# A change to a kernel

A Trainium2 kernel in raw Bass. Each change is traced through the code before it is run; then its result is given, and at the end why.

## The inputs

From the reference program:

~~~python
kernel_name = 'mk_dlrm_tower_d1_rec_r8_0fd68d'
~~~

The reference program's inputs, by name, type and shape:

~~~text
dense_ctx: float32 [512, 16]
ids: int32 [512, 32]
tbl_0: float32 [1000, 64]
tbl_1: float32 [1000, 64]
tbl_2: float32 [1000, 64]
tbl_3: float32 [12500, 64]
tbl_4: float32 [125000, 64]
tbl_5: float32 [12500, 64]
tbl_6: float32 [12500, 64]
tbl_7: float32 [1250, 64]
tbl_8: float32 [12500, 64]
tbl_9: float32 [12500, 64]
tbl_10: float32 [12500, 64]
tbl_11: float32 [12500, 64]
tbl_12: float32 [12500, 64]
tbl_13: float32 [12500, 64]
tbl_14: float32 [125000, 64]
tbl_15: float32 [1000, 64]
tbl_16: float32 [1000, 64]
tbl_17: float32 [12500, 64]
tbl_18: float32 [1250, 64]
tbl_19: float32 [12500, 64]
tbl_20: float32 [1250, 64]
tbl_21: float32 [12500, 64]
tbl_22: float32 [12500, 64]
tbl_23: float32 [1250, 64]
tbl_24: float32 [12500, 64]
tbl_25: float32 [1000, 64]
tbl_26: float32 [1000, 64]
tbl_27: float32 [1000, 64]
tbl_28: float32 [1000, 64]
tbl_29: float32 [1000, 64]
tbl_30: float32 [12500, 64]
tbl_31: float32 [12500, 64]
W_top1: float32 [512, 512]
b_top1: float32 [512]
W_top2: float32 [512, 256]
b_top2: float32 [256]
W_top3: float32 [256, 1]
L0_rec_kernel: float32 [64, 496, 64]
~~~

## The kernel

This version passes the check below.

~~~python
import concourse.bass as bass
from concourse import mybir
from contextlib import ExitStack
F32 = mybir.dt.float32
I32 = mybir.dt.int32
MULT = mybir.AluOpType.mult
ADD = mybir.AluOpType.add
IS_EQUAL = mybir.AluOpType.is_equal
NOT_EQUAL = mybir.AluOpType.not_equal
COPY = mybir.ActivationFunctionType.Copy
RELU = mybir.ActivationFunctionType.Relu
P = 128
FEATURES, EMB, BATCH = 32, 64, 512
BTILES = BATCH // P
COUPLES = FEATURES // 2
TABLE_ROWS = (1000, 1000, 1000, 12500, 125000, 12500, 12500, 1250, 12500, 12500, 12500, 12500, 12500, 12500,
              125000, 1000, 1000, 12500, 1250, 12500, 1250, 12500, 12500, 1250, 12500, 1000, 1000, 1000, 1000,
              1000, 12500, 12500)
HOT = (0, 1, 3)
GATHERED = tuple(c for c in range(COUPLES) if c not in HOT)
HOT_ROWS = 1000
HOT_CHUNKS = 8
HOT_PARTS = HOT_ROWS // HOT_CHUNKS
HOT_SPRAYED = HOT_PARTS // 16 * 16
HOT_FEATURES = [n for n in range(FEATURES) if TABLE_ROWS[n] == HOT_ROWS][:2 * len(HOT)]
COLD_FEATURES = [n for n in range(FEATURES) if n not in HOT_FEATURES]
ORDER = [HOT_FEATURES[2 * HOT.index(c) + h] if c in HOT else COLD_FEATURES[2 * GATHERED.index(c) + h]
         for c in range(COUPLES) for h in range(2)]
UNIT = 4
UNITS = {7: (0,), 8: (0,), 9: (0,), 10: (0,), 11: (0,), 12: (0,), 13: (0,), 14: (0,)}
UNIT_NUMBER = {(c, n): u for u, (c, n) in enumerate((c, n) for c in sorted(UNITS) for n in UNITS[c])}
UNIT_PAIRS = 4 * UNIT
def steps_of(c):
    units = UNITS.get(c, ())
    taken = [GATHERED[n + i] for n in units for i in range(UNIT)]
    rows = [(c, m) for m in range(c) if m not in taken] + ([(c, None)] if c % 2 else [])
    turned = [(c, n, b) for n in units for b in range(BTILES)]
    both, put = [], 0
    for i, step in enumerate(rows):
        both.append(step)
        while put * len(rows) < (i + 1) * len(turned):
            both.append(turned[put])
            put += 1
    return both
STEPS = [step for c in range(COUPLES) for step in steps_of(c)]
NSTEPS = len(STEPS)
FIRST_STEP = [min((g for g, step in enumerate(STEPS) if step[0] == k), default=0) for k in range(COUPLES)]
IS_UNIT = [len(step) == 3 for step in STEPS]
NUMBER = [sum(IS_UNIT[g] == IS_UNIT[k] for k in range(g)) for g in range(NSTEPS)]
ROW_STEPS = [step for step in STEPS if len(step) == 2]
UNIT_STEPS = [step for step in STEPS if len(step) == 3]
K_AT, UNIT_AT, K_STEPS = {}, {}, []
for _step in STEPS:
    if len(_step) == 2:
        K_AT[_step] = len(K_STEPS)
        K_STEPS.append(_step)
    elif _step[:2] not in UNIT_AT:
        UNIT_AT[_step[:2]] = len(K_STEPS)
        K_STEPS += [(_step[0], GATHERED[_step[1] + _i]) for _i in range(UNIT)]
CHUNK = 8
CHUNKS = len(K_STEPS) // CHUNK
GROUP = 4
GROUPS = len(ROW_STEPS) // GROUP
BLOCK_ROUNDS = 16
BLOCKS = 4
ROW_BLOCKS = BLOCKS - 1
BLOCK_GROUPS = GROUPS // ROW_BLOCKS
STRIP = 32
PAIRS = FEATURES * (FEATURES - 1) // 2
DENSE = 16
H1, H2 = 512, 256
H1T, H2T = H1 // P, H2 // P
PROD_SLOTS = 8
TURNED_SLOTS = 4
BIL_SLOTS = 3
HOT_SLOTS = 8
HOT_AT = CHUNKS - HOT_SLOTS
COPY_EARLY = 0
def arrival_step(c):
    if c < 3:
        return 0
    if c == 3:
        return 3
    return FIRST_STEP[c] - (1 if c < 10 else 3)
def z_row(r, t, h):
    return r // 2 // BLOCK_ROUNDS, STRIP * (2 * (r % 2) + t) + 2 * (r // 2 % BLOCK_ROUNDS) + h
TURN_Z_AT = NSTEPS - 4
READY_BLOCKS = tuple(g for g in range(BLOCKS) if g != ROW_BLOCKS - 1)
ACT_ORDER = sorted([(arrival_step(c) - COPY_EARLY, "copy", c) for c in range(COUPLES)]
                   + [(g, "reduce", NUMBER[g]) for g in range(NSTEPS) if IS_UNIT[g]])
ACT_ORDER = [item[1:] for item in ACT_ORDER]
def build(nc, ids, ids_hot, tables, kpairs, dense_rows, w1, b1, w2, b2, w3, out):
    arrivals_at = {}
    for c in range(COUPLES):
        arrivals_at.setdefault(arrival_step(c), []).append(c)
    ctx = ExitStack()
    with ctx:
        def sb(name, shape, dt=F32):
            return ctx.enter_context(nc.sbuf_tensor(name, shape, dt))
        def sem(name):
            return ctx.enter_context(nc.semaphore(name))
        ids_sb = sb("ids_sb", [P, BTILES, FEATURES], I32)
        x_rows = sb("x_rows", [P, BTILES, len(GATHERED), 2 * EMB])
        hot_row = sb("hot_row", [P, HOT_CHUNKS])
        ident = sb("ident", [P, P])
        x_t = sb("x_t", [P, COUPLES, BATCH])
        k_sb = sb("k_sb", [P, CHUNKS, CHUNK * P])
        prod = sb("prod", [P, PROD_SLOTS, 2, BATCH])
        turned = sb("turned", [P, TURNED_SLOTS, 2, UNIT * 2 * EMB])
        pick = sb("pick", [P, 2 * STRIP - 2])
        late = sb("late", [P, 3, BLOCKS, BATCH])
        z_t = late[:, 0, :, :]
        dense_sb = late[:, 1, 0:ROW_BLOCKS, :]
        z_turned = late[:, 1, ROW_BLOCKS, :].rearrange("p (b n) -> p b n", n=P)
        w1_sb = late[:, 2, :, :]
        b1_sb = sb("b1_sb", [P, H1T])
        w2_sb = sb("w2_sb", [P, H1T, H2])
        b2_sb = sb("b2_sb", [P, H2T])
        w3_sb = sb("w3_sb", [P, H2T, STRIP])
        y_sb = sb("y_sb", [P, P])
        early = late[:, :, :, :].rearrange("p a b n -> p (a b) n")
        hot_ids = early[:, 0:2 * len(HOT), :].bitcast(I32)
        hot_table = early[:, 2 * len(HOT):4 * len(HOT), :].rearrange("p f (c e) -> p f c e", e=EMB)
        k_flat = k_sb[:, :, :].rearrange("p q n -> p (q n)")
        one_hot = k_sb[:, HOT_AT:CHUNKS, :].rearrange("p s (f b) -> p s f b", f=2)
        h2_t = prod[:, 0, :, :]
        h1_t = prod[:, 1:3, :, :].rearrange("p a b n -> p (a b) n")
        bil = ctx.enter_context(nc.psum_tensor("bil", [P, BIL_SLOTS, 2, BATCH], F32))
        z_ps = ctx.enter_context(nc.psum_tensor("z_ps", [P, BATCH], F32))
        t_ps = ctx.enter_context(nc.psum_tensor("t_ps", [P, BATCH], F32))
        ids_in = sem("ids_in")
        dense_in = [sem(f"dense_in{g}") for g in range(ROW_BLOCKS)]
        weights_in = sem("weights_in")
        zeroed = sem("zeroed")
        pick_zeroed = sem("pick_zeroed")
        ident_ready = sem("ident_ready")
        pick_ready = sem("pick_ready")
        gathered = [sem(f"gathered{n}") for n in range(len(GATHERED))]
        rows_numbered = sem("rows_numbered")
        hot_ids_in = [sem(f"hot_ids_in{n}") for n in range(len(HOT))]
        hot_table_in = [sem(f"hot_table_in{n}") for n in range(len(HOT))]
        hot_made = sem("hot_made")
        hot_used = sem("hot_used")
        x_made = sem("x_made")
        x_ready = sem("x_ready")
        k_in = [sem(f"k_in{q}") for q in range(CHUNKS)]
        bil_done = sem("bil_done")
        prod_done = sem("prod_done")
        turned_done = sem("turned_done")
        reduced = sem("reduced")
        z_rows_made = sem("z_rows_made")
        z_rows_copied = sem("z_rows_copied")
        summed = sem("summed")
        z_copied = sem("z_copied")
        h1_sum = sem("h1_sum")
        h1_ready = sem("h1_ready")
        h2_sum = sem("h2_sum")
        h2_ready = sem("h2_ready")
        y_sum = sem("y_sum")
        y_ready = sem("y_ready")
        y_out = sem("y_out")
        block = ctx.enter_context(nc.Block())
        @block.gpsimd
        def _(pool):
            pool.wait_ge(zeroed, 1)
            nc.gpsimd.affine_select(out=ident[:, :], in_=ident[:, :], compare_op=NOT_EQUAL, fill=1.0,
                                    base=0, pattern=[[-1, P]], channel_multiplier=1).then_inc(ident_ready, 1)
            nc.gpsimd.iota(hot_row[:, :], pattern=[[1, HOT_CHUNKS]], base=0,
                           channel_multiplier=HOT_CHUNKS,
                           allow_small_or_imprecise_dtypes=True).then_inc(rows_numbered, 1)
            pool.wait_ge(ids_in, 16)
            for n, k in enumerate(GATHERED):
                for half in range(2):
                    for c in range(BTILES):
                        nc.gpsimd.indirect_dma_start(
                            x_rows[:, c, n, half * EMB:(half + 1) * EMB], None, tables[2 * k + half],
                            bass.IndirectOffsetOnAxis(ap=ids_sb[:, c, 2 * k + half:2 * k + half + 1], axis=0),
                        ).then_inc(gathered[n], 16)
        @block.sync
        def _(sp):
            sp.dma_start(ids_sb[:, :, :], ids).then_inc(ids_in, 16)
            def load_hot(n):
                sp.dma_start(hot_ids[:, 2 * n:2 * n + 2, :],
                             ids_hot[n:n + 1, :, :].broadcast_to([P, 2, BATCH])).then_inc(hot_ids_in[n], 16)
            def load_k(q):
                sp.dma_start(k_sb[:, q, :], kpairs[q, :, :]).then_inc(k_in[q], 16)
            load_hot(0)
            load_hot(1)
            load_k(0)
            load_hot(2)
            for q in range(1, HOT_AT):
                load_k(q)
            sp.wait_ge(hot_used, HOT_CHUNKS * len(HOT))
            for q in range(HOT_AT, CHUNKS):
                load_k(q)
                if q < HOT_AT + ROW_BLOCKS:
                    g = q - HOT_AT
                    sp.dma_start(dense_sb[:, g, :], dense_rows[:, g, :]).then_inc(dense_in[g], 16)
                elif q >= HOT_AT + BLOCKS:
                    g = q - HOT_AT - BLOCKS
                    sp.dma_start(w1_sb[:, g, :], w1[:, g, :]).then_inc(weights_in, 16)
                    sp.dma_start(w2_sb[:, g, :], w2[:, g, :]).then_inc(weights_in, 16)
            for dst, src in ((b1_sb[:, :], b1), (b2_sb[:, :], b2), (w3_sb[:, :, :], w3)):
                sp.dma_start(dst, src).then_inc(weights_in, 16)
            sp.wait_ge(y_ready, 1)
            sp.dma_start(out, y_sb[0:P:STRIP, :]).then_inc(y_out, 16)
            sp.wait_ge(y_out, 16)
        @block.scalar
        def _(act):
            for n in range(len(HOT)):
                for h in range(2):
                    rows = tables[2 * HOT[n] + h].rearrange("(p c) e -> p c e", c=HOT_CHUNKS)
                    for first, last in ((0, HOT_SPRAYED), (HOT_SPRAYED, HOT_PARTS)):
                        act.dma_start(hot_table[first:last, 2 * n + h, :, :],
                                      rows[first:last, :, :]).then_inc(hot_table_in[n], 16)
            def copy_x(c):
                if c in HOT:
                    act.wait_ge(hot_used, HOT_CHUNKS * (HOT.index(c) + 1))
                else:
                    act.wait_ge(x_made, GATHERED.index(c) + 1)
                nc.scalar.activation(x_t[:, c, :], t_ps[:, :], COPY).then_inc(x_ready, 1)
            def reduce(u):
                c, n, b = UNIT_STEPS[u]
                act.wait_ge(turned_done, u + 1)
                first = UNIT_PAIRS * UNIT_NUMBER[c, n]
                for i in range(UNIT_PAIRS):
                    t, k = divmod(i, 2 * UNIT)
                    products = turned[:, u % TURNED_SLOTS, t, k * EMB:(k + 1) * EMB]
                    last = nc.scalar.activation(products, products, COPY,
                                                accum_out=z_turned[:, b, first + i:first + i + 1])
                last.then_inc(reduced, 1)
            for kind, i in ACT_ORDER:
                if kind == "copy":
                    copy_x(i)
                else:
                    reduce(i)
            act.wait_ge(z_rows_made, 1)
            nc.scalar.activation(z_t[:, ROW_BLOCKS, :], t_ps[:, :], COPY).then_inc(z_rows_copied, 1)
            act.wait_ge(weights_in, 16 * (2 * BLOCKS + 3))
            for n in range(H1T):
                act.wait_ge(h1_sum, n + 1)
                nc.scalar.activation(h1_t[:, n, :], bil[:, n // 2, n % 2, :], RELU,
                                     bias=b1_sb[:, n:n + 1]).then_inc(h1_ready, 1)
            for n in range(H2T):
                act.wait_ge(h2_sum, n + 1)
                nc.scalar.activation(h2_t[:, n, :], bil[:, 2, n, :], RELU,
                                     bias=b2_sb[:, n:n + 1]).then_inc(h2_ready, 1)
            act.wait_ge(y_sum, 1)
            nc.scalar.activation(y_sb[:, :], t_ps[:, 0:P], COPY).then_inc(y_ready, 1)
        @block.vector
        def _(dve):
            nc.vector.memset(ident[:, :], 0.0).then_inc(zeroed, 1)
            nc.vector.memset(pick[:, :], 0.0).then_inc(pick_zeroed, 1)
            dve.wait_ge(pick_zeroed, 1)
            nc.vector.memset(pick[0:EMB, STRIP - 2:STRIP - 1], 1.0)
            nc.vector.memset(pick[EMB:P, STRIP - 1:STRIP], 1.0).then_inc(pick_ready, 1)
            def match(n):
                dve.wait_ge(hot_ids_in[n], 16)
                for c in range(HOT_CHUNKS):
                    made = n * HOT_CHUNKS + c
                    if made >= HOT_SLOTS:
                        dve.wait_ge(hot_used, made - HOT_SLOTS + 1)
                    nc.vector.tensor_scalar(one_hot[0:HOT_PARTS, made % HOT_SLOTS, :, :],
                                            hot_ids[0:HOT_PARTS, 2 * n:2 * n + 2, :],
                                            hot_row[0:HOT_PARTS, c:c + 1], None, IS_EQUAL).then_inc(hot_made, 1)
            def multiply(g):
                dve.wait_ge(bil_done, g + 1)
                k = NUMBER[g]
                if IS_UNIT[g]:
                    c, n, b = STEPS[g]
                    if k >= TURNED_SLOTS:
                        dve.wait_ge(reduced, k - TURNED_SLOTS + 1)
                    x = x_rows[:, b:b + 1, n:n + UNIT, :].rearrange("p a c e -> p a (c e)").broadcast_to(
                        [P, 2, UNIT * 2 * EMB])
                    nc.vector.tensor_tensor(turned[:, k % TURNED_SLOTS, :, :], bil[:, g % BIL_SLOTS, :, :],
                                            x, MULT).then_inc(turned_done, 1)
                    return
                c, m = STEPS[g]
                if k >= PROD_SLOTS:
                    dve.wait_ge(summed, (k - PROD_SLOTS) // GROUP + 1)
                if m is None:
                    x = x_t[:, c - 1:c + 1, :]
                else:
                    x = x_t[:, m:m + 1, :].broadcast_to([P, 2, BATCH])
                nc.vector.tensor_tensor(prod[:, k % PROD_SLOTS, :, :], bil[:, g % BIL_SLOTS, :, :],
                                        x, MULT).then_inc(prod_done, 1)
            def finish_block(g):
                dve.wait_ge(summed, BLOCK_GROUPS * (g + 1))
                dve.wait_ge(dense_in[g], 16)
                nc.vector.tensor_tensor(z_t[:, g, :], z_ps[:, :], dense_sb[:, g, :], ADD).then_inc(z_copied, 1)
            dve.wait_ge(rows_numbered, 1)
            for n in range(len(HOT)):
                match(n)
            for g in range(NSTEPS):
                k = NUMBER[g]
                if not IS_UNIT[g] and k % (GROUP * BLOCK_GROUPS) == GROUP + 1 and k > GROUP + 1:
                    finish_block(k // (GROUP * BLOCK_GROUPS) - 1)
                multiply(g)
            finish_block(ROW_BLOCKS - 1)
        @block.tensor
        def _(pe):
            def look_up(c):
                n = HOT.index(c)
                pe.wait_ge(hot_table_in[n], 64)
                if c >= 1:
                    pe.wait_ge(x_ready, c)
                for q in range(HOT_CHUNKS):
                    made = n * HOT_CHUNKS + q
                    pe.wait_ge(hot_made, made + 1)
                    for h in range(2):
                        last = nc.tensor.matmul(
                            t_ps[h * EMB:(h + 1) * EMB, :], hot_table[0:HOT_PARTS, 2 * n + h, q, :],
                            one_hot[0:HOT_PARTS, made % HOT_SLOTS, h, :],
                            start=(q == 0), stop=(q == HOT_CHUNKS - 1), tile_position=(0, h * EMB))
                    last.then_inc(hot_used, 1)
            def transpose(c):
                n = GATHERED.index(c)
                pe.wait_ge(gathered[n], 16 * 2 * BTILES)
                if c >= 1:
                    pe.wait_ge(x_ready, c)
                for b in range(BTILES):
                    last = nc.tensor.transpose(t_ps[:, b * P:(b + 1) * P], x_rows[:, b, n, :], ident[:, :])
                last.then_inc(x_made, 1)
            def arrive(c):
                if c in HOT:
                    look_up(c)
                else:
                    transpose(c)
            def wait_slot(g):
                if g >= BIL_SLOTS:
                    if IS_UNIT[g - BIL_SLOTS]:
                        pe.wait_ge(turned_done, NUMBER[g - BIL_SLOTS] + 1)
                    else:
                        pe.wait_ge(prod_done, NUMBER[g - BIL_SLOTS] + 1)
            def wait_weights(at):
                if at not in weights_waited:
                    weights_waited.add(at)
                    pe.wait_ge(k_in[at], 16)
            def contract(g):
                if g == FIRST_STEP[STEPS[g][0]]:
                    pe.wait_ge(x_ready, STEPS[g][0] + 1)
                wait_slot(g)
                if IS_UNIT[g]:
                    c, n, b = STEPS[g]
                    at = UNIT_AT[c, n]
                    wait_weights(at // CHUNK)
                    wait_weights((at + UNIT - 1) // CHUNK)
                    for t in range(2):
                        rows = slice(t * EMB, (t + 1) * EMB)
                        last = nc.tensor.matmul(
                            bil[:, g % BIL_SLOTS, t, :], x_t[rows, c, b * P:(b + 1) * P],
                            k_flat[rows, at * P:(at + UNIT) * P], start=True, stop=True, tile_position=(t * EMB, 0))
                    last.then_inc(bil_done, 1)
                    return
                c, m = STEPS[g]
                at = K_AT[c, m]
                wait_weights(at // CHUNK)
                for t in range(2):
                    rows = slice(t * EMB, (t + 1) * EMB)
                    moving = c - 1 if m is None and t == 0 else c
                    last = nc.tensor.matmul(
                        bil[:, g % BIL_SLOTS, t, :], k_flat[rows, at * P:(at + 1) * P],
                        x_t[rows, moving, :], start=True, stop=True, tile_position=(t * EMB, 0))
                last.then_inc(bil_done, 1)
            def sum_group(q):
                pe.wait_ge(prod_done, GROUP * (q + 1))
                if q % BLOCK_GROUPS == 0 and q > 0:
                    pe.wait_ge(z_copied, q // BLOCK_GROUPS)
                for k in range(GROUP * q, GROUP * (q + 1)):
                    s = k // 2 % BLOCK_ROUNDS
                    for t in range(2):
                        strip = 2 * (k % 2) + t
                        last = nc.tensor.matmul(
                            z_ps[strip * STRIP:(strip + 1) * STRIP, :],
                            pick[:, STRIP - 2 - 2 * s:2 * STRIP - 2 - 2 * s],
                            prod[:, k % PROD_SLOTS, t, :],
                            start=(s == 0), stop=(s == BLOCK_ROUNDS - 1), tile_position=(0, strip * STRIP))
                last.then_inc(summed, 1)
            weights_waited = set()
            pe.wait_ge(ident_ready, 1)
            pe.wait_ge(pick_ready, 1)
            for g in range(NSTEPS):
                for c in arrivals_at.get(g, []):
                    arrive(c)
                if g == TURN_Z_AT:
                    pe.wait_ge(reduced, len(UNIT_STEPS))
                    pe.wait_ge(x_ready, COUPLES)
                    for b in range(BTILES):
                        last = nc.tensor.transpose(t_ps[:, b * P:(b + 1) * P], z_turned[:, b, :], ident[:, :])
                    last.then_inc(z_rows_made, 1)
                contract(g)
                if not IS_UNIT[g] and NUMBER[g] % GROUP == GROUP - 1 and NUMBER[g] >= GROUP:
                    sum_group(NUMBER[g] // GROUP - 1)
            def sum_ready_blocks(n):
                for g in READY_BLOCKS:
                    nc.tensor.matmul(bil[:, n // 2, n % 2, :], w1_sb[:, g, n * P:(n + 1) * P], z_t[:, g, :],
                                     start=(g == 0), stop=False)
            pe.wait_ge(weights_in, 16 * (2 * BLOCKS + 3))
            pe.wait_ge(z_copied, ROW_BLOCKS - 1)
            pe.wait_ge(z_rows_copied, 1)
            pe.wait_ge(prod_done, len(ROW_STEPS) - 1)
            pe.wait_ge(turned_done, len(UNIT_STEPS))
            sum_ready_blocks(0)
            sum_ready_blocks(1)
            sum_group(GROUPS - 1)
            sum_ready_blocks(2)
            sum_ready_blocks(3)
            pe.wait_ge(z_copied, ROW_BLOCKS)
            for n in range(H1T):
                nc.tensor.matmul(bil[:, n // 2, n % 2, :], w1_sb[:, ROW_BLOCKS - 1, n * P:(n + 1) * P],
                                 z_t[:, ROW_BLOCKS - 1, :], start=False, stop=True).then_inc(h1_sum, 1)
            for n, m in ((0, 0), (1, 0), (0, 1), (2, 0), (1, 1), (3, 0), (2, 1), (3, 1)):
                if m == 0:
                    pe.wait_ge(h1_ready, n + 1)
                last = nc.tensor.matmul(bil[:, 2, m, :], w2_sb[:, n, m * P:(m + 1) * P], h1_t[:, n, :],
                                        start=(n == 0), stop=(n == H1T - 1))
                if n == H1T - 1:
                    last.then_inc(h2_sum, 1)
            for m in range(H2T):
                pe.wait_ge(h2_ready, m + 1)
                for c in range(BTILES):
                    last = nc.tensor.matmul(
                        t_ps[c * STRIP:(c + 1) * STRIP, 0:P], w3_sb[:, m, :], h2_t[:, m, c * P:(c + 1) * P],
                        start=(m == 0), stop=(m == H2T - 1), tile_position=(0, c * STRIP))
            last.then_inc(y_sum, 1)
def kernel(**inputs):
    import numpy as np
    import concourse.bacc as bacc
    from concourse.bass_utils import run_bass_kernel_spmd
    first, second = np.triu_indices(FEATURES, k=1)
    number = {(int(i), int(j)): n for n, (i, j) in enumerate(zip(first, second))}
    def pair(step, t, h):
        c, m = step
        if m is not None:
            return ORDER[2 * c + t], ORDER[2 * m + h]
        if h == t:
            return None
        return ORDER[2 * (c - 1 + t) + t], ORDER[2 * (c - 1 + t) + h]
    weight = np.asarray(inputs["L0_rec_kernel"])
    both = np.concatenate([weight.transpose(1, 0, 2), weight.transpose(1, 2, 0),
                           np.zeros((1, EMB, EMB), weight.dtype)])
    chosen = np.full((len(K_STEPS), 2, 2), 2 * PAIRS)
    row_of = np.full((BLOCKS, P), PAIRS)
    dense_of = np.full((ROW_BLOCKS, P), DENSE)
    for at, step in enumerate(K_STEPS):
        for t in range(2):
            for h in range(2):
                features = pair(step, t, h)
                if features is not None:
                    b, a = features
                    chosen[at, t, h] = number[min(a, b), max(a, b)] + PAIRS * (b < a)
    empty = 0
    for r, step in enumerate(ROW_STEPS):
        for t in range(2):
            for h in range(2):
                at = z_row(r, t, h)
                features = pair(step, t, h)
                if features is None:
                    row_of[at], dense_of[at] = PAIRS + empty, empty
                    empty += 1
                else:
                    row_of[at] = number[min(features), max(features)]
    for (c, n), u in UNIT_NUMBER.items():
        for i in range(UNIT_PAIRS):
            t, k = divmod(i, 2 * UNIT)
            features = pair((c, GATHERED[n + k // 2]), t, k % 2)
            row_of[ROW_BLOCKS, UNIT_PAIRS * u + i] = number[min(features), max(features)]
    kpairs = both[chosen].transpose(0, 1, 3, 2, 4).reshape(CHUNKS, CHUNK, P, P).transpose(0, 2, 1, 3).reshape(
        CHUNKS, P, CHUNK * P)
    w1 = np.asarray(inputs["W_top1"])
    w1_rows = w1[row_of]
    dense = np.asarray(inputs["dense_ctx"]).T
    dense_rows = np.concatenate([dense, np.zeros((1, BATCH), dense.dtype)], axis=0)[dense_of]
    w3 = np.zeros((P, H2T, STRIP), w1.dtype)
    w3[:, :, 0] = np.asarray(inputs["W_top3"]).reshape(H2T, P).T
    ids = np.asarray(inputs["ids"])[:, ORDER]
    hot_columns = [2 * c + h for c in HOT for h in range(2)]
    arrays = {
        "ids": ids.reshape(BTILES, P, FEATURES).transpose(1, 0, 2),
        "ids_hot": ids[:, hot_columns].T.reshape(len(HOT), 2, BATCH),
        **{f"tbl_{n}": np.asarray(inputs[f"tbl_{n}"]) for n in range(FEATURES)},
        "kpairs": kpairs,
        "dense_rows": dense_rows.transpose(1, 0, 2),
        "w1": w1_rows.transpose(1, 0, 2),
        "b1": np.asarray(inputs["b_top1"]).reshape(H1T, P).T,
        "w2": np.asarray(inputs["W_top2"]).reshape(H1T, P, H2).transpose(1, 0, 2),
        "b2": np.asarray(inputs["b_top2"]).reshape(H2T, P).T,
        "w3": w3,
    }
    nc = bacc.Bacc("TRN2", target_bir_lowering=False, num_devices=1)
    aps = {}
    for name in list(arrays):
        array = np.ascontiguousarray(arrays.pop(name))
        arrays[name + "_dram"] = array
        aps[name] = nc.dram_tensor(name + "_dram", array.shape, mybir.dt.from_np(array.dtype),
                                   kind="ExternalInput").ap()
    out = nc.dram_tensor("out_dram", (BATCH, 1), F32, kind="ExternalOutput").ap()
    build(nc, aps["ids"], aps["ids_hot"], [aps[f"tbl_{n}"] for n in ORDER], aps["kpairs"], aps["dense_rows"],
          aps["w1"], aps["b1"], aps["w2"], aps["b2"], aps["w3"], out.rearrange("(c b) o -> c (b o)", b=P))
    result = run_bass_kernel_spmd(nc, [arrays], core_ids=[0])
    return result.results[0]["out_dram"]
~~~

## The check

Each version is built for the chip and then run in the instruction-level simulator with its race detector on. The run must end, and the outputs must be finite and agree with the reference within bounds. A version can fail by a data race, a semaphore race, a deadlock, NaN or inf, wrong values, a read of memory that it has not written, or a refusal by the build. The simulator fills memory that was never written with NaN and refuses most reads of bytes that still belong to an earlier tile.

## Change 1, to the kernel above

~~~diff
--- before.py
+++ after.py
@@ -27,22 +27,28 @@
 ORDER = [HOT_FEATURES[2 * HOT.index(c) + h] if c in HOT else COLD_FEATURES[2 * GATHERED.index(c) + h]
          for c in range(COUPLES) for h in range(2)]
 UNIT = 4
-UNITS = {7: (0,), 8: (0,), 9: (0,), 10: (0,), 11: (0,), 12: (0,), 13: (0,), 14: (0,)}
+UNITS = {8: (0,), 9: (0,), 10: (0,), 11: (0, 4), 12: (0, 4), 13: (0, 4), 14: (0, 4), 15: (4,)}
 UNIT_NUMBER = {(c, n): u for u, (c, n) in enumerate((c, n) for c in sorted(UNITS) for n in UNITS[c])}
 UNIT_PAIRS = 4 * UNIT
+HELD = {13: 4, 14: 4}
 def steps_of(c):
     units = UNITS.get(c, ())
     taken = [GATHERED[n + i] for n in units for i in range(UNIT)]
     rows = [(c, m) for m in range(c) if m not in taken] + ([(c, None)] if c % 2 else [])
+    held = rows[:HELD.get(c, 0)]
+    rows = rows[len(held):]
     turned = [(c, n, b) for n in units for b in range(BTILES)]
+    if not rows:
+        return turned, held
     both, put = [], 0
     for i, step in enumerate(rows):
         both.append(step)
         while put * len(rows) < (i + 1) * len(turned):
             both.append(turned[put])
             put += 1
-    return both
-STEPS = [step for c in range(COUPLES) for step in steps_of(c)]
+    return both, held
+STEPS = [step for c in range(COUPLES) for step in steps_of(c)[0]] + [
+    step for c in range(COUPLES) for step in steps_of(c)[1]]
 NSTEPS = len(STEPS)
 FIRST_STEP = [min((g for g, step in enumerate(STEPS) if step[0] == k), default=0) for k in range(COUPLES)]
 IS_UNIT = [len(step) == 3 for step in STEPS]
@@ -61,21 +67,23 @@
 CHUNKS = len(K_STEPS) // CHUNK
 GROUP = 4
 GROUPS = len(ROW_STEPS) // GROUP
-BLOCK_ROUNDS = 16
 BLOCKS = 4
-ROW_BLOCKS = BLOCKS - 1
-BLOCK_GROUPS = GROUPS // ROW_BLOCKS
+ROUNDS = (16, 16, 8, 0)
+ROW_BLOCKS = 3
+UNITS_BLOCK = 3
+ROUND_AT = tuple(sum(ROUNDS[:g]) for g in range(BLOCKS + 1))
+LAST_GROUP = tuple(ROUND_AT[g + 1] // 2 - 1 for g in range(ROW_BLOCKS))
+BLOCK_UNITS = 8
 STRIP = 32
 PAIRS = FEATURES * (FEATURES - 1) // 2
 DENSE = 16
 H1, H2 = 512, 256
 H1T, H2T = H1 // P, H2 // P
 PROD_SLOTS = 8
-TURNED_SLOTS = 4
+TURNED_SLOTS = 5
 BIL_SLOTS = 3
 HOT_SLOTS = 8
 HOT_AT = CHUNKS - HOT_SLOTS
-COPY_EARLY = 0
 def arrival_step(c):
     if c < 3:
         return 0
@@ -83,11 +91,22 @@
         return 3
     return FIRST_STEP[c] - (1 if c < 10 else 3)
 def z_row(r, t, h):
-    return r // 2 // BLOCK_ROUNDS, STRIP * (2 * (r % 2) + t) + 2 * (r // 2 % BLOCK_ROUNDS) + h
-TURN_Z_AT = NSTEPS - 4
+    g = max(g for g in range(ROW_BLOCKS) if ROUND_AT[g] <= r // 2)
+    return g, STRIP * (2 * (r % 2) + t) + 2 * (r // 2 - ROUND_AT[g]) + h
+def unit_row(c, n):
+    u = UNIT_NUMBER[c, n]
+    if u < BLOCK_UNITS:
+        return UNITS_BLOCK, UNIT_PAIRS * u
+    return ROW_BLOCKS - 1, STRIP * (u - BLOCK_UNITS) + STRIP // 2
+FIRST_BY_POOL = 20
+BY_POOL = [u >= FIRST_BY_POOL and u % 2 == 0 for u in range(len(UNIT_STEPS))]
+AMONG = [sum(BY_POOL[k] == BY_POOL[u] for k in range(u)) for u in range(len(UNIT_STEPS))]
+BY_EITHER = (len(BY_POOL) - sum(BY_POOL), sum(BY_POOL))
+DVE_COPIES = 8
+TURN_Z_AT = NSTEPS - 6
 READY_BLOCKS = tuple(g for g in range(BLOCKS) if g != ROW_BLOCKS - 1)
-ACT_ORDER = sorted([(arrival_step(c) - COPY_EARLY, "copy", c) for c in range(COUPLES)]
-                   + [(g, "reduce", NUMBER[g]) for g in range(NSTEPS) if IS_UNIT[g]])
+ACT_ORDER = sorted([(arrival_step(c), "copy", c) for c in range(DVE_COPIES)]
+                   + [(g, "reduce", NUMBER[g]) for g in range(NSTEPS) if IS_UNIT[g] and not BY_POOL[NUMBER[g]]])
 ACT_ORDER = [item[1:] for item in ACT_ORDER]
 def build(nc, ids, ids_hot, tables, kpairs, dense_rows, w1, b1, w2, b2, w3, out):
     arrivals_at = {}
@@ -111,13 +130,14 @@
         late = sb("late", [P, 3, BLOCKS, BATCH])
         z_t = late[:, 0, :, :]
         dense_sb = late[:, 1, 0:ROW_BLOCKS, :]
-        z_turned = late[:, 1, ROW_BLOCKS, :].rearrange("p (b n) -> p b n", n=P)
         w1_sb = late[:, 2, :, :]
         b1_sb = sb("b1_sb", [P, H1T])
         w2_sb = sb("w2_sb", [P, H1T, H2])
         b2_sb = sb("b2_sb", [P, H2T])
         w3_sb = sb("w3_sb", [P, H2T, STRIP])
         y_sb = sb("y_sb", [P, P])
+        z_turned = (sb("z_turned", [P, BTILES, P]),
+                    late[:, 1, ROW_BLOCKS, :].rearrange("p (b n) -> p b n", n=P))
         early = late[:, :, :, :].rearrange("p a b n -> p (a b) n")
         hot_ids = early[:, 0:2 * len(HOT), :].bitcast(I32)
         hot_table = early[:, 2 * len(HOT):4 * len(HOT), :].rearrange("p f (c e) -> p f c e", e=EMB)
@@ -143,11 +163,14 @@
         hot_used = sem("hot_used")
         x_made = sem("x_made")
         x_ready = sem("x_ready")
+        x_ready_late = sem("x_ready_late")
         k_in = [sem(f"k_in{q}") for q in range(CHUNKS)]
         bil_done = sem("bil_done")
         prod_done = sem("prod_done")
         turned_done = sem("turned_done")
-        reduced = sem("reduced")
+        reduced = [sem("reduced_by_act"), sem("reduced_by_pool")]
+        z_turned_zeroed = sem("z_turned_zeroed")
+        units_added = sem("units_added")
         z_rows_made = sem("z_rows_made")
         z_rows_copied = sem("z_rows_copied")
         summed = sem("summed")
@@ -176,6 +199,23 @@
                             x_rows[:, c, n, half * EMB:(half + 1) * EMB], None, tables[2 * k + half],
                             bass.IndirectOffsetOnAxis(ap=ids_sb[:, c, 2 * k + half:2 * k + half + 1], axis=0),
                         ).then_inc(gathered[n], 16)
+            def reduce(u):
+                c, n, b = UNIT_STEPS[u]
+                pool.wait_ge(turned_done, u + 1)
+                pool.wait_ge(z_turned_zeroed, 1)
+                block, first = unit_row(c, n)
+                products = turned[:, u % TURNED_SLOTS, :, :].rearrange("p t (k e) -> p (t k) e", e=EMB)
+                half = EMB // 2
+                while half > 1:
+                    nc.gpsimd.tensor_tensor(products[:, :, 0:half], products[:, :, 0:half],
+                                            products[:, :, half:2 * half], ADD)
+                    half //= 2
+                nc.gpsimd.tensor_tensor(
+                    z_turned[block - ROW_BLOCKS + 1][:, b, first:first + UNIT_PAIRS].rearrange("p (k o) -> p k o", o=1),
+                    products[:, :, 0:1], products[:, :, 1:2], ADD).then_inc(reduced[1], 1)
+            for u in range(len(UNIT_STEPS)):
+                if BY_POOL[u]:
+                    reduce(u)
         @block.sync
         def _(sp):
             sp.dma_start(ids_sb[:, :, :], ids).then_inc(ids_in, 16)
@@ -222,13 +262,15 @@
             def reduce(u):
                 c, n, b = UNIT_STEPS[u]
                 act.wait_ge(turned_done, u + 1)
-                first = UNIT_PAIRS * UNIT_NUMBER[c, n]
+                act.wait_ge(z_turned_zeroed, 1)
+                block, first = unit_row(c, n)
                 for i in range(UNIT_PAIRS):
                     t, k = divmod(i, 2 * UNIT)
                     products = turned[:, u % TURNED_SLOTS, t, k * EMB:(k + 1) * EMB]
                     last = nc.scalar.activation(products, products, COPY,
-                                                accum_out=z_turned[:, b, first + i:first + i + 1])
-                last.then_inc(reduced, 1)
+                                                accum_out=z_turned[block - ROW_BLOCKS + 1][
+                                                    :, b, first + i:first + i + 1])
+                last.then_inc(reduced[0], 1)
             for kind, i in ACT_ORDER:
                 if kind == "copy":
                     copy_x(i)
@@ -269,7 +311,8 @@
                 if IS_UNIT[g]:
                     c, n, b = STEPS[g]
                     if k >= TURNED_SLOTS:
-                        dve.wait_ge(reduced, k - TURNED_SLOTS + 1)
+                        before = k - TURNED_SLOTS
+                        dve.wait_ge(reduced[BY_POOL[before]], AMONG[before] + 1)
                     x = x_rows[:, b:b + 1, n:n + UNIT, :].rearrange("p a c e -> p a (c e)").broadcast_to(
                         [P, 2, UNIT * 2 * EMB])
                     nc.vector.tensor_tensor(turned[:, k % TURNED_SLOTS, :, :], bil[:, g % BIL_SLOTS, :, :],
@@ -284,26 +327,39 @@
                     x = x_t[:, m:m + 1, :].broadcast_to([P, 2, BATCH])
                 nc.vector.tensor_tensor(prod[:, k % PROD_SLOTS, :, :], bil[:, g % BIL_SLOTS, :, :],
                                         x, MULT).then_inc(prod_done, 1)
+            def copy_x(c):
+                dve.wait_ge(x_made, GATHERED.index(c) + 1)
+                nc.vector.tensor_copy(x_t[:, c, :], t_ps[:, :]).then_inc(x_ready_late, 1)
             def finish_block(g):
-                dve.wait_ge(summed, BLOCK_GROUPS * (g + 1))
+                dve.wait_ge(summed, LAST_GROUP[g] + 1)
                 dve.wait_ge(dense_in[g], 16)
                 nc.vector.tensor_tensor(z_t[:, g, :], z_ps[:, :], dense_sb[:, g, :], ADD).then_inc(z_copied, 1)
             dve.wait_ge(rows_numbered, 1)
             for n in range(len(HOT)):
                 match(n)
+            nc.vector.memset(z_turned[0][:, :, :], 0.0).then_inc(z_turned_zeroed, 1)
             for g in range(NSTEPS):
-                k = NUMBER[g]
-                if not IS_UNIT[g] and k % (GROUP * BLOCK_GROUPS) == GROUP + 1 and k > GROUP + 1:
-                    finish_block(k // (GROUP * BLOCK_GROUPS) - 1)
+                for c in arrivals_at.get(g, []):
+                    if c >= DVE_COPIES:
+                        copy_x(c)
+                for b in range(ROW_BLOCKS - 1):
+                    if not IS_UNIT[g] and NUMBER[g] == GROUP * (LAST_GROUP[b] + 2) + 1:
+                        finish_block(b)
                 multiply(g)
+            dve.wait_ge(units_added, 1)
             finish_block(ROW_BLOCKS - 1)
         @block.tensor
         def _(pe):
+            def wait_x(c):
+                if c < DVE_COPIES:
+                    pe.wait_ge(x_ready, c + 1)
+                else:
+                    pe.wait_ge(x_ready_late, c - DVE_COPIES + 1)
             def look_up(c):
                 n = HOT.index(c)
                 pe.wait_ge(hot_table_in[n], 64)
                 if c >= 1:
-                    pe.wait_ge(x_ready, c)
+                    wait_x(c - 1)
                 for q in range(HOT_CHUNKS):
                     made = n * HOT_CHUNKS + q
                     pe.wait_ge(hot_made, made + 1)
@@ -316,8 +372,7 @@
             def transpose(c):
                 n = GATHERED.index(c)
                 pe.wait_ge(gathered[n], 16 * 2 * BTILES)
-                if c >= 1:
-                    pe.wait_ge(x_ready, c)
+                wait_x(c - 1)
                 for b in range(BTILES):
                     last = nc.tensor.transpose(t_ps[:, b * P:(b + 1) * P], x_rows[:, b, n, :], ident[:, :])
                 last.then_inc(x_made, 1)
@@ -338,7 +393,7 @@
                     pe.wait_ge(k_in[at], 16)
             def contract(g):
                 if g == FIRST_STEP[STEPS[g][0]]:
-                    pe.wait_ge(x_ready, STEPS[g][0] + 1)
+                    wait_x(STEPS[g][0])
                 wait_slot(g)
                 if IS_UNIT[g]:
                     c, n, b = STEPS[g]
@@ -364,18 +419,23 @@
                 last.then_inc(bil_done, 1)
             def sum_group(q):
                 pe.wait_ge(prod_done, GROUP * (q + 1))
-                if q % BLOCK_GROUPS == 0 and q > 0:
-                    pe.wait_ge(z_copied, q // BLOCK_GROUPS)
+                if q - 1 in LAST_GROUP:
+                    pe.wait_ge(z_copied, LAST_GROUP.index(q - 1) + 1)
                 for k in range(GROUP * q, GROUP * (q + 1)):
-                    s = k // 2 % BLOCK_ROUNDS
+                    block = z_row(k, 0, 0)[0]
+                    s = k // 2 - ROUND_AT[block]
                     for t in range(2):
                         strip = 2 * (k % 2) + t
                         last = nc.tensor.matmul(
                             z_ps[strip * STRIP:(strip + 1) * STRIP, :],
                             pick[:, STRIP - 2 - 2 * s:2 * STRIP - 2 - 2 * s],
                             prod[:, k % PROD_SLOTS, t, :],
-                            start=(s == 0), stop=(s == BLOCK_ROUNDS - 1), tile_position=(0, strip * STRIP))
+                            start=(s == 0), stop=(s == ROUNDS[block] - 1), tile_position=(0, strip * STRIP))
                 last.then_inc(summed, 1)
+            def wait_reduced(count):
+                pe.wait_ge(reduced[0], count - sum(BY_POOL[:count]))
+                if sum(BY_POOL[:count]):
+                    pe.wait_ge(reduced[1], sum(BY_POOL[:count]))
             weights_waited = set()
             pe.wait_ge(ident_ready, 1)
             pe.wait_ge(pick_ready, 1)
@@ -383,10 +443,10 @@
                 for c in arrivals_at.get(g, []):
                     arrive(c)
                 if g == TURN_Z_AT:
-                    pe.wait_ge(reduced, len(UNIT_STEPS))
-                    pe.wait_ge(x_ready, COUPLES)
+                    wait_reduced(BLOCK_UNITS * BTILES)
+                    wait_x(COUPLES - 1)
                     for b in range(BTILES):
-                        last = nc.tensor.transpose(t_ps[:, b * P:(b + 1) * P], z_turned[:, b, :], ident[:, :])
+                        last = nc.tensor.transpose(t_ps[:, b * P:(b + 1) * P], z_turned[1][:, b, :], ident[:, :])
                     last.then_inc(z_rows_made, 1)
                 contract(g)
                 if not IS_UNIT[g] and NUMBER[g] % GROUP == GROUP - 1 and NUMBER[g] >= GROUP:
@@ -403,6 +463,11 @@
             sum_ready_blocks(0)
             sum_ready_blocks(1)
             sum_group(GROUPS - 1)
+            wait_reduced(len(UNIT_STEPS))
+            for b in range(BTILES):
+                last = nc.tensor.matmul(z_ps[:, b * P:(b + 1) * P], z_turned[0][:, b, :], ident[:, :],
+                                        start=False, stop=(b == BTILES - 1), skip_group_check=True)
+            last.then_inc(units_added, 1)
             sum_ready_blocks(2)
             sum_ready_blocks(3)
             pe.wait_ge(z_copied, ROW_BLOCKS)
@@ -460,11 +525,12 @@
                     empty += 1
                 else:
                     row_of[at] = number[min(features), max(features)]
-    for (c, n), u in UNIT_NUMBER.items():
+    for c, n in UNIT_NUMBER:
         for i in range(UNIT_PAIRS):
             t, k = divmod(i, 2 * UNIT)
             features = pair((c, GATHERED[n + k // 2]), t, k % 2)
-            row_of[ROW_BLOCKS, UNIT_PAIRS * u + i] = number[min(features), max(features)]
+            block, row = unit_row(c, n)
+            row_of[block, row + i] = number[min(features), max(features)]
     kpairs = both[chosen].transpose(0, 1, 3, 2, 4).reshape(CHUNKS, CHUNK, P, P).transpose(0, 2, 1, 3).reshape(
         CHUNKS, P, CHUNK * P)
     w1 = np.asarray(inputs["W_top1"])
~~~

### Trace

1. Hunks in order.
 - Step tables: `UNITS` grows to 12 units; `HELD` moves 4 rows each of couples 13 and 14 to the end of `STEPS`.
 - `ROUNDS = (16, 16, 8, 0)`, `LAST_GROUP`, `BLOCK_UNITS`; `TURNED_SLOTS` goes 4 to 5 (SBUF).
 - `z_row`, `unit_row`, `BY_POOL`, `AMONG`, `DVE_COPIES`, `TURN_Z_AT`, `ACT_ORDER`.
 - `z_turned` becomes a pair: a new SBUF tensor and the old view in `late`.
 - Semaphores `x_ready_late`, `reduced[0..1]`, `z_turned_zeroed`, `units_added`.
 - Pool gains `reduce` after the gathers; ScalarE's `reduce` is re-addressed.
 - DVE: slot wait, `copy_x` for c >= 8, `finish_block`, memset of `z_turned[0]`.
 - PE: `wait_x`, `sum_group` by `ROUNDS`, `wait_reduced`, and four accumulating matmuls into `z_ps`.
 - Host: `row_of` through `unit_row`.

2. Counts. Without units there are 120 + 8 = 128 row steps. Twelve units take 48, leaving 80 rows and 48 unit steps, so `NSTEPS` = 128. `K_STEPS` = 80 + 48 = 128, giving 16 chunks. `GROUPS` = 20 and the rounds total 40 = 16+16+8. `GATHERED` is 2,4,5,...,15, so n=0 takes 2,4,5,6 (first used at c=8) and n=4 takes 7,8,9,10 (first used at c=11). Every taken couple is below c. For c=13 the remaining rows are 0,1,3,11,12,None; four are held and two stay. For c=0 `rows` is empty and `turned, held` is returned empty. Couples end at steps 32 (c=7), 40, 50, 60, 72, 84, 94, 104, 120, then 8 held rows. Counts agree.

3. Rows of z. `ROUND_AT` = (0,16,32,40,40) and `LAST_GROUP` = (7,15,19). Row 79 has r//2 = 39, block 2, s = 7, so each strip of block 2 uses rows 0..15. Units 8..11 go to `STRIP*(u-8)+16`, 16 rows each, filling 16..31 of the four strips. Units 0..7 fill all 128 rows of block 3. No row of w1 is counted twice, and the host uses the same `unit_row`.

4. SBUF in bytes per partition: ids 512, x_rows 26624, hot_row 32, ident 512, x_t 32768, k_sb 65536, prod 32768, turned 5*4096 = 20480, pick 248, late 24576, b1 16, w2 4096, b2 8, w3 256, y 512, z_turned 2048. The sum is 210992. The Trainium skill's SBUF page gives 224 KiB less 16 KiB of DMA scratch, about 208 KiB = 212992. About 2000 bytes remain, enough for small padding.

5. Does `copy_x` on DVE race over `t_ps` or `x_t`? Couple 8 arrives at step 31: PE runs `wait_x(7)`, which is `x_ready` >= 8, transposes, and increments `x_made`. DVE waits for `x_made`, copies and increments `x_ready_late`. Couple 9 (step 39) waits `x_ready_late` >= 1 before overwriting `t_ps`. Couple 15 arrives at 101 and waits for 7. DVE's own later read of `x_t[:, c]` follows `bil_done`, which PE raises only after `wait_x(c)` at `FIRST_STEP`, so even the same-engine read-after-write passes through a semaphore. All hot couples lie below 8. DVE copies before `multiply(g)` and PE transposes before `contract(g)`, so no cycle closes.

6. Slots of `turned`. Unit k uses k%5. k=5 waits `reduced[0]` >= 1. k=25 has before=20, by Pool, `AMONG`=0, so `reduced[1]` >= 1. k=47 has before=42, Pool, AMONG 11, so >= 12. ScalarE visits its units in step order and Pool in u order, so each count names the right unit. Each semaphore has one incrementing engine. Pool first issues its gathers, none of which depends on steps.

7. Pool's tree. halves run 32,16,8,4,2, then columns 0 and 1 are added: 64 values summed. `(t k)` order equals `i = t*8+k`. Operands are fp32 SBUF, legal for Pool. The final output `[P,16,1]` matches its inputs. In-place `in0` and `out` name the same elements and `in1` is disjoint.

8. Question: level 16 reads what level 32 wrote, with no wait between, and only the last instruction increments. Is that a race? The skill's GPSIMD page says core k starts N+1 as soon as it finishes its share of N, and warns of reads of partitions a different core wrote. Here every operand keeps all 128 partitions with the same start, so core k reads only its own 16 partitions. By that account the chain is ordered within each core. The skill does not state how a detector judges this; a general caution about deep pipelines exists, and DVE's `pick_zeroed` wait guards such a case on another engine. This stays as the main residual risk.

9. First writers. DVE memsets `z_turned[0]` before step 0; ScalarE and Pool wait `z_turned_zeroed`. All 128 columns of `z_turned[1]` for all four b are written by u < 32. It overlays `hot_table` (row 7 of `early`), but its writers wait for `turned_done`, reached only after PE's look-ups.

10. Row sums. `finish_block(0)` comes at row 37, waiting `summed` >= 8, given by `sum_group(7)` after contract of row 35. `sum_group(8)` after row 39 waits `z_copied` >= 1, raised before row 37's multiply. PE's contract of row 39 needs only a multiply three steps back, so it proceeds. Block 1: row 69 waits 16, from `sum_group(15)` after row 67; `sum_group(16)` after row 71 waits `z_copied` >= 2. `prod` reuse at k=40 waits `summed` >= 9, from row 39. No cycle.

11. Turning z at step 122: `wait_reduced(32)` asks 26 of ScalarE and 6 (u=20..30 even) of Pool. `wait_x(15)` frees `t_ps`. ScalarE copies it after its list. Those reductions depend only on earlier steps.

12. Added units. After `sum_group(19)`, `wait_reduced(48)` asks 34 and 14. `z_turned[0][:, b, :]` against `ident` gives [unit row, batch], accumulated with `start=False`. The strip matmuls wrote all 32 partitions and 512 columns of each strip, with zeros in rows 16..31, so the written bits are set and the add is true. PE keeps matmul order. Memset zeros leave strip rows 0..15 intact. DVE waits `units_added` before `finish_block(2)`, so no bank conflict. `skip_group_check=True` covers the adds after `stop`.

13. Tail. Step 126 uses bil slot 0 and is row 78; `prod_done` >= 79 frees it before `sum_ready_blocks(0)` and `(1)`. Step 127 is row 79 in slot 1, freed by `prod_done` >= 80 in `sum_group(19)` before `sum_ready_blocks(2)`. Step 125 in slot 2 is done as well.

14. Weighing. Counts, slots, ordering and space close. The riskiest new access is Pool's `products[:, :, half:2 * half]` read after the previous level's write; step 8 closes it by identical partitions per core, though not by a wait. The forecast is a pass, with a Pool data race the likeliest way to be wrong.

Verdict before the run: it passes the check (chance of passing: 69 in 100).

### Result

The version failed with a data race.

~~~text
RaceCondition: Single-core race (core 0)
READ(turned) without proper synchronization with prior op WRITE(turned) which is Pool instruction #112, but this READ is only synchronized with Pool instructions through #7.
Prior Instruction I-372 :  PL TensorTensor wait:S[z_turned_zeroed]>=1 out=[dt.float32@turned_set:[[5120, 128], [64, 16], [1, 32]]] in=[dt.float32@turned_set:[[5120, 128], [64, 16], [1, 32]], dt.float32@turned_set+32:[[5120, 128], [64, 16], [1, 32]]] op=AluOpType.add 
Current Instruction I-373 :  PL TensorTensor out=[dt.float32@turned_set:[[5120, 128], [64, 16], [1, 16]]] in=[dt.float32@turned_set:[[5120, 128], [64, 16], [1, 16]], dt.float32@turned_set+16:[[5120, 128], [64, 16], [1, 16]]] op=AluOpType.add 
~~~

## Trying a fix

Step 8 found this: I-373 reads `turned` columns 0:32 of each product, which I-372 (Pool #112) wrote, with no wait between, and identical partitions do not satisfy the detector. Each of the five levels needs a completion wait before the next level and before the final add.

~~~diff
--- before.py
+++ after.py
@@ -170,4 +170,5 @@
         turned_done = sem("turned_done")
         reduced = [sem("reduced_by_act"), sem("reduced_by_pool")]
+        folded = sem("folded")
         z_turned_zeroed = sem("z_turned_zeroed")
         units_added = sem("units_added")
@@ -207,7 +208,10 @@
                 products = turned[:, u % TURNED_SLOTS, :, :].rearrange("p t (k e) -> p (t k) e", e=EMB)
                 half = EMB // 2
+                levels = 5 * AMONG[u]
                 while half > 1:
                     nc.gpsimd.tensor_tensor(products[:, :, 0:half], products[:, :, 0:half],
-                                            products[:, :, half:2 * half], ADD)
+                                            products[:, :, half:2 * half], ADD).then_inc(folded, 1)
+                    levels += 1
+                    pool.wait_ge(folded, levels)
                     half //= 2
                 nc.gpsimd.tensor_tensor(
~~~

Each level now increments `folded`, and Pool waits for that count before the next read, the final add included. Fourteen Pool units give 70 increments; `5 * AMONG[u]` carries the base across units. Only Pool increments it, and every later increment follows the previous wait, so no deadlock or semaphore race arises. No SBUF is added. The remaining risk is a second fault hidden by the first, chiefly in the late `z_ps` adds. Chance of passing: 85 in 100.

The patched version passed the check.

The run confirms that a completion wait between the levels and before the final add removes the reported race, and that the late `z_ps` adds feared in the forecast pass; the patched version was not run on a chip. The patch cures the fault. It gives up the overlap of consecutive Pool adds within a unit and keeps the rest of the change. No other printed place shows the same slip.

## Why change 1 failed

Issue order on Pool's queue does not count as synchronization: a read of what an earlier Pool instruction wrote needs a wait or an explicit drain that covers that write's completion. That issue order does not count here comes from the message. Before the change Pool did no arithmetic on `turned`; ScalarE alone reduced it, and no activation there read another's output.

Chip harm is unclear: the Trainium skill's GPSIMD page warns of stale reads of partitions that a different core wrote, and here each core reads its own partitions.

The trace in hindsight. Step 8 quoted the right hazard and closed it wrongly. It took "core k starts N+1 as soon as it finishes its share of N" to mean that a core's own writes have landed before its next reads. The Trainium skill's GPSIMD page separates data landed in SBUF (`WR_drained`) from data merely pushed by the Q7, and says completion gates what waits on the semaphore. Step 8 also left open how a detector judges the chain, then step 14 closed the point "by identical partitions per core, though not by a wait".

The printed code held a hint. DVE waits on `pick_zeroed` between its own memset and the overlapping memsets after it, on one engine. The new tree had dependent Pool adds with only the last one carrying `.then_inc(reduced[1], 1)`; the patched version puts an increment and a wait on each level.

The counts and waits of steps 2, 4, 5, 6, 10 and 11 hold. Step 14 did name this Pool race as the likeliest failure.

To carry over. When a raw Bass change adds a chain of Pool instructions that read what the previous one wrote in SBUF, look for a completion increment and wait between each pair; equal partitions on each core did not satisfy the race detector here.
